# A change to a kernel

A Trainium2 kernel in raw Bass. Each change is traced through the code before it is run; then its result is given, and at the end why.

## The inputs

From the reference program:

~~~python
kernel_name = 'mk_gnn_preln_d4_gnn_r8_2ea745'
~~~

The reference program's inputs, by name, type and shape:

~~~text
x: float32 [12500, 64]
src: int32 [212500]
dst: int32 [212500]
edge_attr_64: float32 [212500, 64]
edge_attr_8: float32 [212500, 8]
edge_type_8: int32 [212500]
L0_gnn_W1: float32 [128, 128]
L0_gnn_b1: float32 [128]
L0_gnn_W2: float32 [128, 128]
L0_gnn_b2: float32 [128]
L0_gnn_W3: float32 [128, 64]
L0_gnn_b3: float32 [64]
L1_gnn_edge_matrix: float32 [8, 4096]
L1_gnn_w_ih: float32 [192, 64]
L1_gnn_w_hh: float32 [192, 64]
L1_gnn_b_ih: float32 [192]
L1_gnn_b_hh: float32 [192]
L2_gnn_pp_W1: float32 [64, 64]
L2_gnn_pp_b1: float32 [64]
L2_gnn_pp_W2: float32 [64, 64]
L2_gnn_pp_b2: float32 [64]
L2_gnn_pi_W1: float32 [128, 64]
L2_gnn_pi_b1: float32 [64]
L2_gnn_pi_W2: float32 [64, 64]
L2_gnn_pi_b2: float32 [64]
L2_gnn_pi_W3: float32 [64, 512]
L2_gnn_ii_W1: float32 [64, 64]
L2_gnn_ii_b1: float32 [64]
L2_gnn_ii_W2: float32 [64, 64]
L2_gnn_ii_b2: float32 [64]
L3_gnn_W1_l: float32 [64, 128]
L3_gnn_b1: float32 [128]
L3_gnn_W1_r: float32 [64, 128]
L3_gnn_W2_l: float32 [128, 64]
L3_gnn_b2: float32 [64]
L3_gnn_W2_r: float32 [128, 64]
~~~

## The kernel

This version passes the check below. Parts that the changes do not touch are left out, as marked.

~~~python
import concourse.bass as bass
from concourse import mybir
from contextlib import ExitStack
F32 = mybir.dt.float32
I32 = mybir.dt.int32
BF16 = mybir.dt.bfloat16
FP16 = mybir.dt.float16
ALU = mybir.AluOpType
ACT = mybir.ActivationFunctionType
AX = mybir.AxisListType
P128 = 128
D = 64
H = 128
NT = 8
NBAS = 8
CE = 512
TL = CE // P128
W = 64
RING = 8
# ... lines 20 to 22 left out
GB = GN // P128
PB = 16
SN = 256
SB = SN // P128
WAIT_TURNS = 5
WN = 4
# ... lines 29 to 34 left out
BS = BD // SUB
# ... lines 36 to 39 left out
EPS = 1e-5
CLIP = 40.0
def build_gnn(nc, t, out, n_nodes, chunks, np_nodes):
    NP, CH = np_nodes, chunks
    ITERS = CH // RING
# ... lines 45 to 62 left out
    with ctx:
# ... lines 64 to 71 left out
        tab_u = dram("tab_u", [NP, D])
        tab_v = dram("tab_v", [NP, D])
# ... lines 74 to 117 left out
        stat = sb("stat", [P128, 4, SB])
# ... lines 119 to 151 left out
        def by_block(tile_):
            return tile_.rearrange("p (k c) -> p k c", k=SB)
# ... lines 154 to 158 left out
        next_h = by_block(node_mem(896, SB * D))
        square = by_block(node_mem(1024, SB * D))
        rows_out = by_block(node_mem(1152, SB * H))
        sum2 = node_mem(12 * CE, SN)
        square2 = by_block(node_mem(12 * CE + SN, SB * D))
# ... lines 164 to 195 left out
        def carve(width):
            first = free_at[0]
# ... lines 198 to 250 left out
        def bank(n):
            return ps[:, n * 512:(n + 1) * 512]
# ... lines 253 to 276 left out
        gru_of = Flow("gru", staged=1, turned=2, lifted=2, formed=3, shaped=3, mixed=2, ordered=20, normed=1, settled=1,
# ... lines 278 to 281 left out
        act_turn = sem("act_turn")
# ... lines 283 to 313 left out
        decoding = sem("decoding")
# ... lines 315 to 361 left out
        def done(g, it, u, back=0):
            return g + it * RING + (u + 1 + RING - back)
        def done2(g, it, u, back=0):
            return g + it * RP + (u + 1 + RP - back)
        def done2_of(n, g, it, u, step, back=0):
            return g * n + it * (RP * n) + (u * n + step + 1 + RP * n - back)
        def done_of(n, g, it, u, step, back=0):
            return g * n + it * (RING * n) + (u * n + step + 1 + RING * n - back)
        PARTS = [(b, min(b + PB, NB)) for b in range(0, NB, PB)]
# ... lines 371 to 380 left out
        def flow_value(flow, name, turn0, g, n=0):
            return (turn0 + g) * flow.adds[name] + (n + 1)
        def wait_flow(eng, flow, name, turn0, g, n=0):
            eng.wait_ge(flow.sems[name], flow_value(flow, name, turn0, g, n))
        def wait_free(eng, flow, turn0, g):
            eng.wait_ge(flow.sems["stored"], (turn0 + g) * flow.adds["stored"] + 16)
        def wait_flow_end(eng, turn, flow, P):
            eng.wait_ge(flow.sems["stored"], P * (SG * flow.adds["stored"]) + 16)
# ... lines 389 to 502 left out
        def _(sp):
# ... lines 504 to 511 left out
            for flow, dst, src in FIRST_STORED:
                sp.dma_start(dst, src).then_inc(flow.sems["stored"], 16)
# ... lines 514 to 523 left out
            def windows(e, rows, table, width, extra, used):
                wait_stores(sp, AFTER[e])
                with sp.Fori(0, P) as p:
# ... lines 527 to 529 left out
                    with sp.Fori(0, ITERS) as it:
                        base = bases_of(mybir.EngineType.SP, it * RING)
                        for u in range(RING):
# ... lines 533 to 537 left out
                            sp.dma_start(mov[rows, u % SL, :].bitcast(I32),
                                         t["dst_row"][:, bass.ds((it * RING + u) * CE, CE)].to_broadcast([D, CE])) \
                              .then_inc(win_loaded[u], 16)
                            sp.dma_start(win[rows, u % SL, 0:width], table[bass.ds(base[u], W), :]) \
# ... lines 542 to 551 left out
            windows(0, slice(D, P128), tab_g, H, [(mov[0:D], t["ea64_T"])], used0)
# ... lines 553 to 560 left out
            for j in range(NG):
                for k in range(GB):
                    rows = slice((j * GB + k) * (P128 * NT), (j * GB + k + 1) * (P128 * NT))
                    sp.wait_ge(msg_settled, j * GB + k + 1)
                    sp.dma_start(tab_msg[rows, :].rearrange("(p t) c -> p (t c)", t=NT), outs[:, k, :]) \
                      .then_inc(stored[k], 16)
            def store_rows(flow, g, turn0, tables, tile_):
                sp.wait_ge(flow.sems["settled"], flow_value(flow, "settled", turn0, g) + (flow is gru_of))
                sp.sem_inc(sp_turn, 1)
                for n, table in enumerate(tables):
                    sp.dma_start(table[bass.ds(g * SN, SN), :].rearrange("(k p) c -> p k c", p=P128),
                                 tile_(g)[:, :, n * D:(n + 1) * D]).then_inc(flow.sems["stored"], 16)
# ... lines 573 to 579 left out
            behind = WAIT_TURNS + 1
            with sp.Fori(0, P) as p:
                turn0 = sp.snap(p * SG)
                groups0 = sp.snap(p * (ITERS - 1))
# ... lines 584 to 588 left out
                def take_starts(g):
                    sp.wait_ge(slots_taken, groups0 + g + 1)
                    sp.sem_inc(sp_turn, 1)
                    sp.dma_start(st_i[:, 0:WN], start_tab[bass.ds(g * GW, GW), :]).then_inc(starts_in, 16)
                    sp.dma_start(st_i[:, WN:WN + 1], start_tab[bass.ds(g * GW + 1, GW), 0:1],
# ... lines 594 to 596 left out
                def load_slots(g, part):
                    firsts = nc.values_load_multi_w_load_instructions(
                        e0_list[:, part * FR:(part + 1) * FR], engines=[mybir.EngineType.SP], min_val=0, max_val=CH * CE,
                        skip_runtime_bounds_check_because="the list holds counts of edges")[1]
                    if part == GW // FR - 1:
                        list_starts(g + 1)
                    for n in range(FR):
                        k = part * FR + n
                        sp.dma_start(wsrc[k:k + 1, :], src_lin[0:1, bass.ds(firsts[n], P128)]).then_inc(slots_in, 16)
                def store_piece(it, m):
                    sp.wait_ge(moved_out, pieces0 + (it - 2) * (GW // 2) + (8 * m + 8 + 2))
                    sp.sem_inc(sp_turn, 1)
                    for part, cols in zip(adj, (slice(0, BC), slice(BC, NBS))):
                        sp.dma_start(part[bass.ds((it - 2) * (SN // SUB) + m, 1)].rearrange("a p b d -> p (a b) d"),
                                     staging[m % 2][:, cols, :]).then_inc(adj_out[m % 2], 16)
                def turn(it, load=True, pieces=True, first_piece=True, uv=True):
                    if load:
                        take_starts(it)
                    for part in range(GW // FR):
                        if load:
# ... lines 617 to 624 stand in the diff
                turn(0, pieces=False, first_piece=False, uv=False)
                turn(1, pieces=False, uv=False)
                with sp.Fori(2, behind) as it:
                    turn(it, uv=False)
                with sp.Fori(behind, ITERS - 1) as it:
                    turn(it)
                turn(ITERS - 1, load=False, first_piece=False)
                for n in range(ITERS - behind, SG):
                    store_rows(gru_of, n, turn0, [tab_u, tab_v], lambda g: rows_out)
# ... lines 634 to 636 left out
            wait_flow_end(sp, sp_turn, gru_of, P)
            with sp.Fori(0, P) as p:
# ... lines 639 to 642 left out
                def load_turn(it, with_nodes):
                    base = bases_of(mybir.EngineType.SP, it * RING)
                    for u in range(RP):
# ... lines 646 to 649 left out
                        for s in range(2):
                            n = it * RING + (u * 2 + s)
                            rows = slice(s * D, (s + 1) * D)
                            sp.dma_start(mov[rows, u, :].bitcast(I32),
                                         t["dst_row"][:, bass.ds(n * CE, CE)].to_broadcast([D, CE])) \
                              .then_inc(pair_loaded[u], 16)
                            sp.dma_start(win[rows, u, rows], tab_v[bass.ds(base[u * 2 + s], W), :]) \
# ... lines 657 to 659 left out
                        if with_nodes and u == 1:
                            store_rows(sum_of, it - (WAIT_TURNS + 3), turn0, [tab_h], h_rows)
# ... lines 662 to 665 left out
                for n in range(ITERS - (WAIT_TURNS + 3), SG):
                    store_rows(sum_of, n, turn0, [tab_h], h_rows)
            wait_flow_end(sp, sp_turn, sum_of, P)
            def load_a(s_, j, c):
                sp.wait_ge(a_used, a_number(s_, j, c) + 1)
                if not isinstance(j, int):
                    sp.sem_inc(sp_turn, 1)
                rows = slice(j * BS, (j + 1) * BS) if isinstance(j, int) else bass.ds(j * BS, BS)
                n = c // (LOADS_A // 2)
                sp.dma_start(a_buf(c), adj[n][rows, :, CUTS[c] - n * BC:CUTS[c + 1] - n * BC, :].rearrange("s p b d -> p s b d")) \
# ... lines 676 to 693 left out
        def _(pool):
# ... lines 695 to 736 left out
            with pool.Fori(0, P) as p:
                g = pool.snap(p * CH)
                first = pool.snap(p * ITERS)
                def load_piece(it):
                    pool.dma_start(piece, t["ea8_T"][:, bass.ds(it * PW, PW)]).then_inc(piece_in, 16)
                def split_piece(it):
                    pool.wait_ge(piece_in, (first + it) * 16 + 16)
                    pool.sem_inc(pool_turn, 1)
                    nc.gpsimd.tensor_copy(piece_parts[0], piece).then_inc(piece_order, 1)
                    pool.wait_ge(piece_order, (first + it) * 4 + 1)
                    nc.gpsimd.tensor_tensor(piece, piece, piece_parts[0], ALU.subtract).then_inc(piece_order, 1)
                    pool.wait_ge(piece_order, (first + it) * 4 + 2)
                    pool.sem_inc(pool_turn, 1)
                    nc.gpsimd.tensor_copy(piece_parts[1], piece).then_inc(piece_order, 1)
                    pool.wait_ge(piece_order, (first + it) * 4 + 3)
                    nc.gpsimd.tensor_tensor(piece_parts[2], piece, piece_parts[1], ALU.subtract).then_inc(piece_order, 1)
                    pool.wait_ge(piece_order, (first + it) * 4 + 4)
# ... lines 754 to 767 left out
                with pool.Fori(0, ITERS) as it:
# ... lines 769 to 774 left out
                    pool.wait_ge(parts_out, (first + it) * 48 + 48)
# ... lines 776 to 806 left out
            wait_flow_end(pool, pool_turn, gru_of, P)
# ... lines 808 to 813 left out
            def gather_rest(s_, table):
                with pool.Fori(0, P) as p:
                    first = pool.snap(p * CH)
                    with pool.Fori(0, RC) as c:
                        pool.wait_ge(rest_listed[s_], (first + c) * 2 + 1)
# ... lines 819 to 827 left out
            with pool.Fori(0, JB) as j:
                load_own(j)
                wait_flow(pool, conv_of, "settled", 0, of_group(j, 1))
# ... lines 831 to 834 left out
        def _(dve):
            for s_, n in ((idx_ready, RING), (selT_built, RING), (sel_built, RING),
                          (agg_added, RING), (hid1_ready, RING), (clipped2, RING),
                          (hid2_ready, RING), (z_done, NBAS * RP), (slots_taken, 1), (sum_order, 5), (gru_of.sems["settled"], 1), (rest_added[0], 1), (rest_added[1], 1)):
# ... lines 839 to 867 left out
            nc.vector.tensor_reduce(out=flag[:, TMP], in_=excess, axis=AX.X, op=ALU.max).then_inc(flagged, 1)
# ... lines 869 to 920 left out
            def set_windows(e, p):
# ... lines 922 to 932 left out
                if e == 2:
                    for s in range(2):
                        rows = slice(s * D, (s + 1) * D)
# ... lines 936 to 952 left out
            def edge_phase(e, make, pieces=None, side=None):
# ... lines 954 to 956 left out
                else:
                    dve.wait_ge(acc_cleared, P * ((e - 1) * SG))
                    dve.sem_inc(dve_turn, 1)
                    wait_flow_end(dve, dve_turn, gru_of, P)
# ... lines 961 to 1106 left out
            def norm_pair(i):
                blocks_i = slice(i * 2 * GB, (i + 1) * 2 * GB)
                rows, to = x[:, blocks_i, :], h[:, blocks_i, :]
                squares = ring_mem[:, 0:2 * GB * D].rearrange("p (k c) -> p k c", k=2 * GB)
                across = [P128, 2 * GB, D]
                total, var, root, step_ = (mean[:, n_ * 2 * GB:(n_ + 1) * 2 * GB] for n_ in range(4))
                order(nc.vector.tensor_reduce(out=total, in_=rows, axis=AX.X, op=ALU.add))
                order(nc.vector.scalar_tensor_tensor(out=to, in0=total.unsqueeze(2).to_broadcast(across),
                                                     scalar=-1.0 / D, in1=rows, op0=ALU.mult, op1=ALU.add))
                order(nc.vector.tensor_tensor(squares, to, to, ALU.mult))
                order(nc.vector.tensor_reduce(out=var, in_=squares, axis=AX.X, op=ALU.add))
                order(nc.vector.tensor_scalar(var, var, 1.0 / D, EPS, ALU.mult, ALU.add))
                order(nc.vector.tensor_scalar(root.bitcast(I32), var.bitcast(I32), 1, None, ALU.logical_shift_right))
                order(nc.vector.tensor_scalar(root.bitcast(I32), root.bitcast(I32), -1.0, float(0x5F3759DF),
                                              ALU.mult, ALU.add))
                for _ in range(3):
                    order(nc.vector.tensor_tensor(step_, var, root, ALU.mult))
                    order(nc.vector.scalar_tensor_tensor(out=step_, in0=step_, scalar=-0.5, in1=root,
                                                         op0=ALU.mult, op1=ALU.mult))
                    order(nc.vector.scalar_tensor_tensor(out=root, in0=step_, scalar=1.5, in1=root,
                                                         op0=ALU.add, op1=ALU.mult))
                nc.vector.scalar_tensor_tensor(out=to, in0=to, scalar=0.0, in1=root.unsqueeze(2).to_broadcast(across),
# ... lines 1129 to 1146 left out
            order(nc.vector.scalar_tensor_tensor(out=step_down, in0=dst_line[:, 1:EW + 1], scalar=0.0, in1=step_down,
                                                 op0=ALU.is_ge, op1=ALU.mult))
            order(nc.vector.tensor_reduce(out=flag[:, UNSORTED], in_=step_down, axis=AX.X, op=ALU.max))
            dve.wait_ge(counts_formed, 2)
            nc.vector.tensor_copy(starts_i, bank(1)[0:NB, 0:P128]).then_inc(laid_out, 1)
            def clear_sums(e, turn0, g):
                cols = acc[0:D, bass.ds(g * SN, SN)]
# ... lines 1154 to 1188 stand in the diff
                v = by_block(bank(1))
                def candidate(g):
                    wait_flow(dve, f, "shaped", t0_, g)
                    clear_sums(1, t0_, g)
                    nc.vector.tensor_tensor(cand, gates[:, :, 0:D], v[:, :, 3 * D:4 * D], ALU.mult) \
                        .then_inc(f.sems["mixed"], 1)
                    wait_flow(dve, f, "mixed", t0_, g)
# ... lines 1196 to 1218 stand in the diff
                def result(g):
                    wait_flow(dve, f, "formed", t0_, g)
                    clear_sums(2, t0_, g)
                    rows = x[:, bass.ds(g * SB, SB), :]
                    nc.vector.scalar_tensor_tensor(out=rows, in0=by_block(bank(7)[:, SN:SN + SB * D]),
                                                   scalar=flag[:, LAST], in1=rows, op0=ALU.mult, op1=ALU.add) \
# ... lines 1225 to 1266 stand in the diff
                    else:
                        dve.wait_ge(hot_built, hots0 + (it - 1) * GW)
                    nc.vector.tensor_copy(codes, bank(1)[:, 0:2 * GW]).then_inc(codes_here, 1)
                def build(u):
                    def hots(it):
                        if u == 0:
                            dve.wait_ge(codes_here, groups0 + it - 1)
# ... lines 1274 to 1283 stand in the diff
                order(nc.vector.tensor_copy(xp_part(q, 0), rows))
                order(nc.vector.tensor_tensor(rows, rows, xp_part(q, 0), ALU.subtract))
                order(nc.vector.tensor_copy(xp_part(q, 1), rows))
                nc.vector.tensor_tensor(xp_part(q, 2), rows, xp_part(q, 1), ALU.subtract).then_inc(split, 1)
            def rest_of_sums(s_, RC):
                order(nc.vector.memset(flag[:, AT], 0.0))
                with dve.Fori(0, P) as p:
                    set_windows(3 + s_, p)
                    first = dve.snap(p * CH)
                    with dve.Fori(0, RC) as c:
                        base = bases_of(mybir.EngineType.DVE, c, 1)
                        dve.wait_ge(rest_added[s_], first + c + 1)
                        nc.vector.tensor_scalar(idx[:, 0, :], src_i[:, bass.ds(c * TL, TL)], 0.0, None, ALU.add) \
                            .then_inc(rest_listed[s_], 1)
                        nc.vector.tensor_tensor(sel_r, rel[:, bass.ds(c * TL, TL)].unsqueeze(2).to_broadcast([P128, TL, W]),
                                                iota_w[:, :].unsqueeze(1).to_broadcast([P128, TL, W]), ALU.is_equal) \
                            .then_inc(rest_listed[s_], 1)
                        dve.wait_ge(rest_summed[s_], first + c + 1)
# ... lines 1302 to 1304 left out
            def sum_block(s_, j, even):
                n0 = 5 * JB * s_
                def after(n):
                    dve.wait_ge(sum_order, 5 * j + (n0 + 5 + n))
# ... lines 1309 to 1311 left out
                after(1)
                nc.vector.tensor_tensor(sum_b, sum_b, bank(6 + even)[0:D, :], ALU.add).then_inc(sum_order, 1)
                after(2)
                nc.vector.tensor_tensor(sum_b, sum_b, bank(4 + even)[0:D, :], ALU.add).then_inc(sum_order, 1)
                after(3)
# ... lines 1317 to 1319 left out
                after(4)
                nc.vector.tensor_scalar(cols, cols, flag[0:D, KEEP], None, ALU.mult).then_inc(sum_order, 1)
            def hidden(j, half_):
                f, g = conv_of, of_group(j, half_)
                left = by_block(bank(1)[:, 0:SB * H])
# ... lines 1325 to 1330 left out
            def rows_q(j, half_):
                f, g = conv_of, of_group(j, half_)
                q = by_block(bank(3)[:, 0:SB * H])
                wait_flow(dve, f, "formed", 0, g, 1)
                wait_free(dve, f, 0, g)
                nc.vector.tensor_copy(rows_o, q[:, :, 0:D]).then_inc(f.sems["ordered"], 1)
                rows = x[:, bass.ds(g * SB, SB), :]
                nc.vector.tensor_tensor(rows, rows, q[:, :, D:2 * D], ALU.add)
# ... lines 1339 to 1345 left out
                nc.vector.tensor_tensor(q_three[:, :, 2 * D:3 * D], left_q, q_three[:, :, D:2 * D], ALU.subtract) \
                    .then_inc(f.sems["settled"], 1)
            def result(j, half_):
# ... lines 1349 to 1356 left out
                ins.then_inc(f.sems["settled"], 1)
            edge_phase(1, plain(1, row_i), gru_pieces, adjacency)
            order(nc.vector.tensor_tensor(flag[:, SPILLS], flag[:, UNSORTED], flag[:, IS_BAD], ALU.max))
            nc.vector.scalar_tensor_tensor(out=flag[0:GW, SPILLS], in0=most, scalar=float(P128), in1=flag[0:GW, SPILLS],
# ... lines 1361 to 1391 left out
        def _(act):
# ... lines 1393 to 1397 left out
            for name, first, last in ((x_ahead, 0, ahead), (x_loaded, ahead, NB))[:1 + (ahead < NB)]:
                act.dma_start(x[:, first:last, :],
                              t["x"][first * P128:last * P128, :].rearrange("(b p) c -> p b c", p=P128)).then_inc(name, 16)
            act.preload_act_table_set("sqrt_and_others")
            def square(q):
                part = slice(*PARTS[q])
                act.wait_ge(first_centred, q + 1)
                nc.scalar.activation(squares_nb[:, part], h[:, part], ACT.Square).then_inc(first_squared, 1)
            def root(q):
                part = slice(*PARTS[q])
# ... lines 1408 to 1410 left out
            def lift_first(j):
# ... lines 1412 to 1414 left out
                nc.scalar.activation(hT[0:D, j % 2, :], bank(j % 2)[0:D, :], ACT.Copy).then_inc(first_lifted, 1)
            def copy_rows(j):
# ... lines 1417 to 1419 left out
                nc.scalar.activation(outs[:, j % GB, :], bank(2 + j % GB), ACT.Copy).then_inc(act_copied, 1)
            act.wait_ge(consts, N_CONSTS)
            for q in range(min(2, len(PARTS))):
                square(q)
            root(0)
            act.wait_ge(bias_rt, 48)
            for j in range(NG):
                q, n = j // GB, j % GB
                lift_first(j)
                if n == 0 and q + 2 < len(PARTS):
                    square(q + 2)
                if n == 1 and q + 1 < len(PARTS):
                    root(q + 1)
# ... lines 1433 to 1438 left out
            with act.Fori(0, P) as p:
# ... lines 1440 to 1456 left out
                def move(it, u, _):
                    act.wait_ge(hid_summed, done(g, it, u))
                    act.wait_ge(agg_done, done(g, it, u, 2))
                    nc.scalar.activation(moved[:, u % 2, :], bank(4 + u % 2)[:, 0:W], ACT.Copy).then_inc(hid_moved, 1)
                chunk_loop(act, [(6, move), (2, soften_size), (4, soften(clipped2, softened2, soft2))])
            def lift_rows(j):
                act.wait_ge(rows_turned, j + 1)
                nc.scalar.activation(hT[0:D, j % 2, :], bank(2 + j % 2)[0:D, :], ACT.Copy).then_inc(rows_lifted, 1)
            lift_rows(0)
            lift_rows(1)
            for j in range(NG):
                for k in range(GB):
                    act.wait_ge(msg_formed, j * GB + k + 1)
                    act.wait_ge(stored[k], j * 16 + stores_by("T1", k))
                    nc.scalar.activation(outs[:, k, :], bank(4 + k), ACT.Copy).then_inc(msg_settled, 1)
                if j + 2 < NG:
                    lift_rows(j + 2)
            for q in range(SRC_ROUNDS):
                act.wait_ge(src_turned, q + 1)
                cols = min(512, EW - q * 512)
                nc.scalar.activation(src_t[:, q * 512:q * 512 + cols], bank((2, 3, 0)[q % 3])[:, 0:cols], ACT.Copy) \
# ... lines 1478 to 1481 left out
            def take_sums(flow, ga, turn0, g, rows, to, with_h):
                chunks = g * RING + WAIT_TURNS * RING if not isinstance(g, int) or (g + WAIT_TURNS) * RING < CH else CH
                act.wait_ge(agg_added, ga + (chunks + RING))
                act.sem_inc(act_turn, 1)
                if with_h:
                    nc.scalar.activation(own_h, h[:, bass.ds(g * SB, SB), :], ACT.Copy)
                nc.scalar.activation(to[0:rows, :], acc[0:rows, bass.ds(g * SN, SN)], ACT.Copy) \
                    .then_inc(flow.sems["staged"], 1)
            def taken(flow, name, turn0, g):
                wait_flow(act, flow, name, turn0, g)
                act.sem_inc(act_turn, 1)
            def gru_chain(ga, turn0, g, move):
                f = gru_of
                move(0)
                take_sums(f, ga, turn0, g, D, own_sum, True)
                wait_flow(act, f, "turned", turn0, g)
                nc.scalar.activation(hT[0:D, 0, 0:SN], bank(0)[0:D, 0:SN], ACT.Copy).then_inc(f.sems["lifted"], 1)
# ... lines 1499 to 1516 stand in the diff
                turn0 = act.snap(p * SG)
                hots0 = act.snap(p * (WG * GW))
                stores0 = act.snap(p * (WG * 64))
                def move_windows(it):
                    def move(u):
                        for n in range(SW // 2):
                            i = u * (SW // 2) + n
                            m, at_ = i // 8, i % 8
                            act.wait_ge(hot_used, hots0 + (it - 2) * GW + (2 * i + 2 + HOTS))
                            act.sem_inc(act_turn, 1)
                            if at_ == 0:
                                act.wait_ge(adj_out[m % 2], stores0 + (it - 2) * 64 + (m // 2 * 32 + 16))
                                act.sem_inc(act_turn, 1)
                            pair_ = ps[:, (4 + i % 2 * 2) * 512:(6 + i % 2 * 2) * 512].rearrange("p (w c) -> p w c", w=2)
                            nc.scalar.activation(
                                staging[m % 2][:, :, at_ * 2 * WN:(at_ + 1) * 2 * WN].rearrange("p b (w d) -> p w b d", w=2),
                                pair_[:, :, 0:CW].rearrange("p w (b d) -> p w b d", d=WN), ACT.Copy).then_inc(moved_out, 1)
                    return move
                with act.Fori(2, WAIT_TURNS + 1) as it:
                    move = move_windows(it)
                    for u in range(RING):
                        move(u)
# ... lines 1539 to 1542 left out
            wait_adj(act, act_turn, P)
            act.preload_act_table_set("exp_and_others")
            with act.Fori(0, P) as p:
                g = act.snap(p * PAIRS)
                ga = act.snap((P * 2 + p) * CH)
                def move_inter(it, u, _):
                    act.wait_ge(inter_done, done2(g, it, u))
                    act.wait_ge(z_done, done2_of(NBAS, g, it, u, NBAS - 1, 2 * NBAS))
                    for s in range(2):
                        for h_ in range(2):
                            ins = nc.scalar.activation(inter[h_ * D:(h_ + 1) * D, u % 2, s, :],
                                                       bank(u % 2)[s * D:(s + 1) * D, :], ACT.Copy)
# ... lines 1555 to 1559 left out
                def move_tan(it, u, _):
                    act.wait_ge(tan_turned, done2(g, it, u))
                    act.wait_ge(agg_done, done(ga, it, 2 * u + 1, 4))
                    nc.scalar.activation(tan[:, u % 2], bank(5).rearrange("p (k c) -> p k c", k=TL), ACT.Copy) \
# ... lines 1564 to 1568 left out
            wait_flow_end(act, act_turn, sum_of, P)
            f = conv_of
            with act.Fori(0, SG2) as g:
                wait_flow(act, f, "turned", 0, g)
                nc.scalar.activation(hT[0:D, 0, 0:SN], bank(0)[0:D, 0:SN], ACT.Copy).then_inc(f.sems["lifted"], 1)
                wait_flow(act, f, "formed", 0, g)
                nc.scalar.activation(self_part, by_block(bank(1)[:, SB * H:2 * SB * H]), ACT.Copy) \
# ... lines 1576 to 1579 left out
                nc.scalar.activation(tT[:, 0, 0:SN], bank(2)[:, 0:SN], ACT.Copy).then_inc(f.sems["lifted"], 1)
                taken(conv_of, "settled", 0, g)
# ... lines 1582 to 1584 left out
            with act.Fori(0, SG2) as g:
                taken(out_of, "settled", 0, g)
# ... lines 1587 to 1589 left out
        def _(pe):
# ... lines 1591 to 1634 left out
            for flow, _, _ in FIRST_STORED:
                pe.wait_ge(flow.sems["stored"], 16)
# ... lines 1637 to 1734 left out
            def gru_pieces(turn0, groups0):
                f = gru_of
                def turn_own(g):
                    wait_flow(pe, f, "staged", turn0, g)
                    pe.sem_inc(pe_turn, 1)
                    pe.wait_ge(f.sems["settled"], (turn0 + g) + 1)
# ... lines 1741 to 1744 left out
                def gru(g):
                    wait_flow(pe, f, "lifted", turn0, g)
                    pe.wait_ge(codes_here, groups0 + (g + WAIT_TURNS) if not isinstance(g, int) or g + WAIT_TURNS < ITERS - 1
                               else groups0 + (ITERS - 1))
# ... lines 1749 to 1753 left out
                    last.then_inc(f.sems["formed"], 1)
                def turn_next(g):
                    wait_flow(pe, f, "normed", turn0, g)
                    pe.sem_inc(pe_turn, 1)
                    for k in range(SB):
                        last = nc.tensor.transpose(bank(0)[0:D, k * P128:(k + 1) * P128], next_h[:, k, :], ident[:, :])
                    last.then_inc(f.sems["turned"], 1)
                def pp1(g):
                    wait_flow(pe, f, "lifted", turn0, g, 1)
                    mm(bank(0)[0:D, SN:2 * SN], w_pp1[:, :], hT[0:D + 1, 1, 0:SN], start=True, stop=True) \
                        .then_inc(f.sems["formed"], 1)
                def rows_uv(g):
                    wait_flow(pe, f, "shaped", turn0, g, 2)
                    for k in range(SB):
# ... lines 1768 to 1774 stand in the diff
                pairs0 = pe.snap(p * (WG * GW // 2))
                def turn_codes(it):
                    pe.wait_ge(codes_laid, groups0 + it)
                    pe.sem_inc(pe_turn, 1)
                    for n, of in enumerate((lo_f, code_f)):
                        last = nc.tensor.transpose(bank(1)[:, n * GW:(n + 1) * GW], of, ident[0:GW, 0:GW])
                    last.then_inc(codes_turned, 1)
                def form(u):
                    def windows(it):
                        for w in range(u * SW, (u + 1) * SW):
                            pe.wait_ge(hot_built, hots0 + (it - 2) * GW + (w + 1))
                            if w % 2 == 0:
                                pe.wait_ge(moved_out, pairs0 + (it - 2) * (GW // 2) + (w // 2 + 1))
                            mm(bank(4 + w % 4)[:, 0:CW], hot_lo[w % HOTS], hot_hi[w % HOTS], start=True, stop=True) \
                                .then_inc(hot_used, 1)
# ... lines 1790 to 1796 stand in the diff
                ga = pe.snap((P * 2 + p) * CH)
                turn0 = pe.snap(p * SG)
                here = gathered_here(2, p)
                def inter_stage(it, u, _):
                    pe.wait_ge(selT_built, gs + it * RP + (u + 1 + RING))
                    pe.wait_ge(inter_moved, done2(g, it, u, 2))
# ... lines 1803 to 1839 left out
                def result2(g):
# ... lines 1841 to 1844 left out
                    last.then_inc(sum_of.sems["formed"], 1)
# ... lines 1846 to 1851 left out
            def turn_own(j, half_):
# ... lines 1853 to 1858 left out
            def conv1(j, half_):
# ... lines 1860 to 1868 left out
                last.then_inc(f.sems["formed"], 1)
# ... lines 1870 to 1876 left out
            def conv2(j, half_):
# ... lines 1878 to 1883 left out
                last.then_inc(f.sems["formed"], 1)
# ... lines 1885 to 1892 left out
            def sum_rest(s_, RC):
                with pe.Fori(0, P) as p:
                    first = pe.snap(p * CH)
                    with pe.Fori(0, RC) as c:
                        pe.wait_ge(rest_in[s_], (first + c) * (16 * TL) + 16 * TL)
                        pe.wait_ge(rest_listed[s_], (first + c) * 2 + 2)
# ... lines 1899 to 1942 left out
def lay_out(i, RNG=RING):
# ... lines 1944 to 1960 left out
    first = np.concatenate([a["dst"][::CE], np.zeros(chunks - len(a["dst"][::CE]), a["dst"].dtype)])
# ... lines 1962 to 1994 left out
~~~

## The check

Each version is built for the chip and then run in the instruction-level simulator with its race detector on. The run must end, and the outputs must be finite and agree with the reference within bounds. A version can fail by a data race, a semaphore race, a deadlock, NaN or inf, wrong values, a read of memory that it has not written, or a refusal by the build. The simulator fills memory that was never written with NaN and refuses most reads of bytes that still belong to an earlier tile.

## Change 1, to the kernel above

~~~diff
--- before.py
+++ after.py
@@ -617,8 +617,8 @@
                             load_slots(it, part)
                         if pieces and part in (0, 2, 4):
                             store_piece(it, part // 2 + 1)
-                        if uv and part == 5:
-                            store_rows(gru_of, it - behind, turn0, [tab_u, tab_v], lambda g: rows_out)
+                    if uv:
+                        store_rows(gru_of, it - behind, turn0, [tab_u, tab_v], lambda g: rows_out)
                     if first_piece:
                         store_piece(it + 1, 0)
                 list_starts(0)
@@ -1154,35 +1154,48 @@
                 nc.vector.tensor_scalar(cols, cols, flag[0:D, KEEP], None, ALU.mult).then_inc(acc_cleared, 1)
             def turn_base(e, p):
                 return dve.snap(p * SG)
-            def norm_group(flow, turn0, g, first, to, squares):
+            running = []
+            def advance():
+                if running and next(running[0], "over") == "over":
+                    running.pop()
+            def finish_running():
+                while running:
+                    advance()
+            def begin(chain, alone):
+                finish_running()
+                running.append(chain)
+                advance()
+                if alone:
+                    finish_running()
+            def norm_group(flow, turn0, g, first, to, squares, done_as):
                 ordered = flow.sems["ordered"]
                 n = [first]
                 def after(ins):
                     ins.then_inc(ordered, 1)
+                    yield
                     dve.wait_ge(ordered, flow_value(flow, "ordered", turn0, g, n[0]))
                     n[0] += 1
                 rows = x[:, bass.ds(g * SB, SB), :]
                 small = [P128, SB, D]
                 dve.sem_inc(dve_turn, 1)
-                after(nc.vector.tensor_reduce(out=stat[:, 0, :], in_=rows, axis=AX.X, op=ALU.add))
-                after(nc.vector.scalar_tensor_tensor(out=to, in0=stat[:, 0, :].unsqueeze(2).to_broadcast(small),
-                                                     scalar=-1.0 / D, in1=rows, op0=ALU.mult, op1=ALU.add))
-                after(nc.vector.tensor_tensor(squares, to, to, ALU.mult))
-                after(nc.vector.tensor_reduce(out=stat[:, 1, :], in_=squares, axis=AX.X, op=ALU.add))
-                after(nc.vector.tensor_scalar(stat[:, 1, :], stat[:, 1, :], 1.0 / D, EPS, ALU.mult, ALU.add))
+                yield from after(nc.vector.tensor_reduce(out=stat[:, 0, :], in_=rows, axis=AX.X, op=ALU.add))
+                yield from after(nc.vector.scalar_tensor_tensor(out=to, in0=stat[:, 0, :].unsqueeze(2).to_broadcast(small),
+                                                                scalar=-1.0 / D, in1=rows, op0=ALU.mult, op1=ALU.add))
+                yield from after(nc.vector.tensor_tensor(squares, to, to, ALU.mult))
+                yield from after(nc.vector.tensor_reduce(out=stat[:, 1, :], in_=squares, axis=AX.X, op=ALU.add))
+                yield from after(nc.vector.tensor_scalar(stat[:, 1, :], stat[:, 1, :], 1.0 / D, EPS, ALU.mult, ALU.add))
                 var, root, step_ = (stat[:, n_, :] for n_ in (1, 2, 3))
-                after(nc.vector.tensor_scalar(root.bitcast(I32), var.bitcast(I32), 1, None, ALU.logical_shift_right))
-                after(nc.vector.tensor_scalar(root.bitcast(I32), root.bitcast(I32), -1.0, float(0x5F3759DF),
-                                              ALU.mult, ALU.add))
+                yield from after(nc.vector.tensor_scalar(root.bitcast(I32), var.bitcast(I32), 1, None, ALU.logical_shift_right))
+                yield from after(nc.vector.tensor_scalar(root.bitcast(I32), root.bitcast(I32), -1.0, float(0x5F3759DF),
+                                                         ALU.mult, ALU.add))
                 for _ in range(3):
-                    after(nc.vector.tensor_tensor(step_, var, root, ALU.mult))
-                    after(nc.vector.scalar_tensor_tensor(out=step_, in0=step_, scalar=-0.5, in1=root,
-                                                         op0=ALU.mult, op1=ALU.mult))
-                    after(nc.vector.scalar_tensor_tensor(out=root, in0=step_, scalar=1.5, in1=root,
-                                                         op0=ALU.add, op1=ALU.mult))
-                return nc.vector.scalar_tensor_tensor(out=to, in0=to, scalar=0.0,
-                                                      in1=root.unsqueeze(2).to_broadcast(small),
-                                                      op0=ALU.max, op1=ALU.mult)
+                    yield from after(nc.vector.tensor_tensor(step_, var, root, ALU.mult))
+                    yield from after(nc.vector.scalar_tensor_tensor(out=step_, in0=step_, scalar=-0.5, in1=root,
+                                                                    op0=ALU.mult, op1=ALU.mult))
+                    yield from after(nc.vector.scalar_tensor_tensor(out=root, in0=step_, scalar=1.5, in1=root,
+                                                                    op0=ALU.add, op1=ALU.mult))
+                nc.vector.scalar_tensor_tensor(out=to, in0=to, scalar=0.0, in1=root.unsqueeze(2).to_broadcast(small),
+                                               op0=ALU.max, op1=ALU.mult).then_inc(flow.sems[done_as], 1)
             def gru_pieces(p):
                 t0_ = turn_base(1, p)
                 f = gru_of
@@ -1196,23 +1209,25 @@
                     nc.vector.tensor_tensor(cand, cand, v[:, :, 2 * D:3 * D], ALU.add).then_inc(f.sems["mixed"], 1)
                 def update(g):
                     wait_flow(dve, f, "shaped", t0_, g, 1)
+                    begin(updating(g), isinstance(g, int))
+                def updating(g):
                     nc.vector.tensor_tensor(delta, h[:, bass.ds(g * SB, SB), :], cand, ALU.subtract) \
                         .then_inc(f.sems["ordered"], 1)
+                    yield
                     wait_flow(dve, f, "ordered", t0_, g, 0)
                     nc.vector.tensor_tensor(delta, delta, gates[:, :, D:2 * D], ALU.mult).then_inc(f.sems["ordered"], 1)
+                    yield
                     wait_flow(dve, f, "ordered", t0_, g, 1)
                     nc.vector.tensor_tensor(delta, delta, cand, ALU.add).then_inc(f.sems["ordered"], 1)
+                    yield
                     wait_flow(dve, f, "ordered", t0_, g, 2)
                     rows = x[:, bass.ds(g * SB, SB), :]
                     nc.vector.scalar_tensor_tensor(out=rows, in0=delta, scalar=flag[:, LAST], in1=rows,
                                                    op0=ALU.mult, op1=ALU.add).then_inc(f.sems["ordered"], 1)
+                    yield
                     wait_flow(dve, f, "ordered", t0_, g, 3)
-                    norm_group(f, t0_, g, 4, next_h, square).then_inc(f.sems["normed"], 1)
-                def rows_uv(g):
-                    wait_flow(dve, f, "formed", t0_, g, 2)
-                    wait_free(dve, f, t0_, g)
-                    nc.vector.tensor_copy(rows_out, by_block(bank(0)[:, 0:SB * H])).then_inc(f.sems["settled"], 1)
-                return [(2, candidate), (3, update), (7, rows_uv)]
+                    yield from norm_group(f, t0_, g, 4, next_h, square, "normed")
+                return [(3, candidate), (4, update), (RING, lambda g: finish_running())]
             def sum_pieces(p):
                 t0_ = turn_base(2, p)
                 f = sum_of
@@ -1225,42 +1240,47 @@
                         .then_inc(f.sems["ordered"], 1)
                     wait_flow(dve, f, "ordered", t0_, g, 0)
                 def norm3(g):
-                    norm_group(f, t0_, g, 1, h[:, bass.ds(g * SB, SB), :], square2).then_inc(f.sems["settled"], 1)
+                    begin(norm_group(f, t0_, g, 1, h[:, bass.ds(g * SB, SB), :], square2, "settled"), True)
                 return [(2, result), (3, norm3)]
             def adjacency(p):
                 groups0 = dve.snap(p * (ITERS - 1))
                 hots0 = dve.snap(p * (WG * GW))
                 def decode(it):
-                    def after(n):
-                        dve.wait_ge(decoding, (groups0 + it) * 6 + (n - 5))
                     dve.wait_ge(slots_in, (groups0 + it) * (16 * GW))
                     dve.sem_inc(dve_turn, 1)
                     dve.wait_ge(starts_in, (groups0 + it) * 32)
                     dve.sem_inc(dve_turn, 1)
+                    begin(decoding_of(it), isinstance(it, int) and it < 2)
+                def decoding_of(it):
+                    def after(n):
+                        yield
+                        dve.wait_ge(decoding, (groups0 + it) * 6 + (n - 5))
                     nc.vector.tensor_copy(at_f.bitcast(I32), wsrc)
                     nc.vector.tensor_copy(st_f, st_i).then_inc(slots_taken, 1)
+                    yield
                     dve.wait_ge(slots_taken, (groups0 + it) + 1)
                     nc.vector.tensor_scalar(lo_f.bitcast(I32), at_f.bitcast(I32), P128 - 1, None, ALU.bitwise_and)
                     nc.vector.tensor_scalar(code_f.bitcast(I32), at_f.bitcast(I32), 7, 2, ALU.logical_shift_right,
                                             ALU.logical_shift_left).then_inc(decoding, 1)
-                    after(0)
+                    yield from after(0)
                     nc.vector.tensor_copy(lo_f, lo_f.bitcast(I32))
                     nc.vector.tensor_copy(code_f, code_f.bitcast(I32))
                     nc.vector.tensor_scalar(ends, st_f[:, 1:WN + 1], st_f[:, 0:1], None, ALU.subtract).then_inc(decoding, 1)
-                    after(1)
+                    yield from after(1)
                     nc.vector.tensor_scalar(at_f, slot_f, ends[:, 0:1], None, ALU.is_ge)
                     nc.vector.tensor_tensor(most, most, ends[:, WN - 1:WN], ALU.max)
                     nc.vector.tensor_scalar(none_f, slot_f, ends[:, WN - 1:WN], 1000.0, ALU.is_ge, ALU.mult) \
                         .then_inc(decoding, 1)
                     for n in range(1, WN - 1):
-                        after(n + 1)
+                        yield from after(n + 1)
                         nc.vector.scalar_tensor_tensor(out=at_f, in0=slot_f, scalar=ends[:, n:n + 1], in1=at_f,
                                                        op0=ALU.is_ge, op1=ALU.add).then_inc(decoding, 1)
-                    after(WN)
+                    yield from after(WN)
                     nc.vector.tensor_tensor(at_f, at_f, none_f, ALU.add).then_inc(decoding, 1)
-                    after(WN + 1)
+                    yield from after(WN + 1)
                     nc.vector.tensor_tensor(code_f, code_f, at_f, ALU.add).then_inc(codes_laid, 1)
                 def take_codes(it):
+                    finish_running()
                     dve.wait_ge(codes_turned, groups0 + it)
                     if isinstance(it, int):
                         dve.wait_ge(hot_used, hots0 + HOTS)
@@ -1274,10 +1294,12 @@
                         for w in range(u * SW, (u + 1) * SW):
                             dve.wait_ge(hot_used, hots0 + (it - 2) * GW + (w + 1))
                             nc.vector.tensor_scalar(hot_lo[w % HOTS], iota_h[:, 0:P128], codes[:, w:w + 1], None, ALU.is_equal)
+                            advance()
                             nc.vector.tensor_scalar(hot_hi[w % HOTS], iota_h[:, 0:CW], codes[:, GW + w:GW + w + 1], None, ALU.is_equal) \
                                 .then_inc(hot_built, 1)
+                            advance()
                     return hots
-                return [(1, 4, False, decode), (1, RING, False, take_codes), *((2, u, True, build(u)) for u in range(RING))]
+                return [(1, 3, False, decode), (1, RING, False, take_codes), *((2, u, True, build(u)) for u in range(RING))]
             def split_h(q):
                 b0, b1 = q * XB, min((q + 1) * XB, NBS)
                 rows = h[:, b0:b1, :]
@@ -1499,18 +1521,22 @@
                 move(1)
                 wait_flow(act, f, "formed", turn0, g)
                 nc.scalar.activation(gates, by_block(bank(1))[:, :, 0:2 * D], ACT.Sigmoid).then_inc(f.sems["shaped"], 1)
+                move(2)
                 wait_flow(act, f, "mixed", turn0, g, 1)
                 nc.scalar.activation(cand, cand, ACT.Tanh).then_inc(f.sems["shaped"], 1)
-                move(2)
                 move(3)
                 move(4)
+                move(5)
                 wait_flow(act, f, "turned", turn0, g, 1)
                 nc.scalar.activation(hT[0:D, 1, 0:SN], bank(0)[0:D, 0:SN], ACT.Copy).then_inc(f.sems["lifted"], 1)
-                move(5)
+                move(6)
                 wait_flow(act, f, "formed", turn0, g, 1)
                 nc.scalar.activation(tT[0:D, 0, 0:SN], bank(0)[0:D, SN:2 * SN], ACT.Tanh).then_inc(f.sems["shaped"], 1)
-                move(6)
                 move(7)
+                wait_flow(act, f, "formed", turn0, g, 2)
+                wait_free(act, f, turn0, g)
+                act.sem_inc(act_turn, 1)
+                nc.scalar.activation(rows_out, by_block(bank(0)[:, 0:SB * H]), ACT.Copy).then_inc(f.sems["settled"], 1)
             wait_stores(act, None)
             with act.Fori(0, P) as p:
                 ga = sums_whole(1, p)
@@ -1768,7 +1794,7 @@
                         last = mm(bank(0)[:, k * H:(k + 1) * H], tT[0:D + 1, 0, k * P128:(k + 1) * P128],
                                   w_uv[:, :], start=True, stop=True)
                     last.then_inc(f.sems["formed"], 1)
-                return [(1, turn_own), (2, gru), (5, turn_next), (6, pp1), (7, rows_uv)]
+                return [(1, turn_own), (2, gru), (6, turn_next), (7, pp1), (RING, rows_uv)]
             with pe.Fori(0, P) as p:
                 groups0 = pe.snap(p * (ITERS - 1))
                 hots0 = pe.snap(p * (WG * GW))
@@ -1790,7 +1816,7 @@
                     return windows
                 chunk_loop(pe, [(3, sum_stage(1, p, D, lambda u: gat(1, u), gathered_here(1, p), (2, 3)))],
                            nodes=(WAIT_TURNS + 1, gru_pieces(pe.snap(p * SG), groups0)),
-                           side=[(1, 6, False, turn_codes), *((2, u, True, form(u)) for u in range(RING))])
+                           side=[(1, 5, False, turn_codes), *((2, u, True, form(u)) for u in range(RING))])
             with pe.Fori(0, P) as p:
                 g = pe.snap(p * PAIRS)
                 gs = pe.snap(p * PAIRS + P * CH)
~~~

### Trace

1. Hunks in order.
 - SP `turn`: `store_rows(gru_of, ...)` moves from part 5 to after all parts. Touches `rows_out`, `tab_u`/`tab_v`, `settled`, `stored`.
 - DVE `running`/`advance`/`begin`: `norm_group` becomes a generator over `stat`, `to`, `squares`, `ordered`, with the last increment named by `done_as`.
 - DVE `updating` is a generator. DVE `rows_uv` is removed. Slots become candidate 3, update 4, finish at RING.
 - `norm3` runs its generator at once.
 - `decode` becomes a generator, slot 4 to 3, and `take_codes` first finishes whatever runs.
 - `build`: one `advance()` after each hot operation.
 - ACT: moves shift by one, and the copy bank 0 to `rows_out` is now on ACT and increments `settled`.
 - PE: turn_next 5 to 6, pp1 6 to 7, rows_uv 7 to RING, turn_codes 6 to 5.

2. Do the generators emit everything with the right counts? `updating` increments `ordered` four times with waits n = 0..3. `norm_group` starts at `first` = 4 and has 5 + 2 + 9 = 16 `after` calls, so n = 4..19. The total is 20, equal to `ordered=20`. In `yield from after(...)` the argument is evaluated first, so the instruction issues, then comes the yield, then the wait just before the dependent instruction. Each RAW inside the chain keeps its wait. For `sum_of` the first is 1, and `norm3` passes `alone=True`, so the order is as before.

3. Can a chain stay open across a loop body? SN = 256 and WN = 4 fit GW = 64, SW = 8 and 32 pairs per group (`8 * m + 8 + 2` with m = 3 gives 34, that is 32 plus two initial). That gives 16 advances per slot. Decode has 1 + 6 = 7 yields and ends within build(3). `updating` has 20 yields: 16 advances in slot 4, 4 in slot 5, so `normed` is issued near w = 41. With an int g (tail turns) `alone` finishes it inline; decode at it < 2, without builds, is inline too. `take_codes` and the RING entry finish any remainder. `begin` finishes decode before update starts. No chain is lost or emitted twice.

4. Interleaving with `hot_lo`/`hot_hi`: `hot_lo` has no increment of its own and relies on the later `hot_hi`. An advance now stands between them. DVE is a strict FIFO by the Trainium skill's TensorE page, and the inserted instruction touches other named buffers. The `hot_used` wait is still before both. `hot_built` still follows both writes.

5. Does PE overwrite bank 1 too early? turn_codes writes `bank(1)[:, 0:2 * GW]` at slot 5, after `codes_laid`. The readers of the gru result in that bank are the ACT sigmoid (before `shaped`) and DVE `candidate` at slot 3. If decode begins before candidate within slot 3, its first segment ends at `slots_taken`; the remaining segments come from build(3)'s advances or the finish at slot 4. Should build(3) precede candidate, `codes_laid` could go first. That node-against-build order sits in omitted lines. Evidence from ACT: `move(0)`, staged, wait turned, `move(1)`. If PE's form(1) preceded turn_own at slot 1, w = 15 would need `moved_out` 8, i.e. six pairs moved, with only four moved while ACT waits for that transpose; the base would hang. So PE nodes precede builds in a slot, and DVE appears to use the same pattern. Further, `update` at slot 4 waits for `shaped` 1, which follows `mixed` 1, and PE form(4) waits for hots of slot 4. Bank 1 is thus free by turn_codes under that order.

6. Next gru write of bank 1: `pe.wait_ge(codes_here, ...)` is unchanged, and `take_codes` stays at RING. That access remains ordered.

7. Deadlock among ACT, PE and DVE, middle turn it = 10, g = 4. Form(u) at w = 8u+7 needs pairs up to 4u+1 moved, which lies within move(u).
 - Slot 2 gru comes after form(1); ACT has done move(1) before waiting for `formed` 0.
 - Candidate at slot 3 comes after build(2). The sigmoid is already out, and ACT then does move(2), whose hots come from build(2), done before candidate. ACT then waits for `mixed` 1, which DVE gives in slot 3.
 - Update at slot 4: tanh needs only that.
 - turn_next at slot 6 comes after form(5), which needs move(5) pairs 20 and 21; ACT does move(5) before waiting for `turned` 1. `normed` comes at w about 41, before PE's slot 6, and DVE's builds there wait for earlier `hot_used`.
 - pp1 at slot 7 comes after form(6); ACT does move(6) first.
 - rows_uv at RING comes after form(7); ACT does tanh then move(7) before waiting for `formed` 2. PE's wait for `shaped` 2 is met before move(7).
 No cycle appears.

8. SP: in turn it, `store_piece(it, 3)` waits for the last pair, move(7). `store_rows` then waits for `settled`, the next ACT action. `store_piece(it + 1, 0)` belongs to turn it+1. ACT's `wait_free` for g needs the first 16 plus 32 per turn, and row g-1 was stored at the end of the previous SP turn. First trip it = 6 gives g = 0, where `stored` 16 comes from FIRST_STORED. The last turn, ITERS - 1, stores g = ITERS - 7+... corrected: ITERS - 1 - 6 = ITERS - 7, and the tail starts at ITERS - 6. No gap. Slots for turn it+1 are still loaded before the decode that uses them.

9. Semaphore `settled` now has a DVE initial increment and ACT increments. Is a wait ambiguous? The DVE one stands at the start of its program; ACT's first comes after `agg_added`, `mixed` and more DVE increments. PE waits for turn0+g+1 in turn_own after `staged`, and SP for turn0+g+2. One producer for each value, in order.

10. Bank 0: rows_uv writes the whole bank after `shaped` 2, when ACT's reads of both halves are issued and complete. ACT reads it after `formed` 2, and turn_own(g+1) waits for `settled` from that very read. DVE no longer touches bank 0. Copy from PSUM to SBUF on ACT is legal, and the Trainium skill's ScalarE page says copy is in every table set.

11. Buffers: `gates`, `cand` and `delta` are read by updating(g) until `normed`; ACT rewrites `gates` only after `turned` 1 of g. `next_h` is read by PE before `turned` 1, and DVE rewrites it one turn later. `clear_sums(1, ...)` still comes after `shaped`, past the staging copy. `lo_f`/`code_f` are now live while the norm runs; their carving is partly omitted, so overlap with `square` or `next_h` cannot be tested.

12. Node position RING: `chunk_loop` is omitted. Side entries already used RING; whether node entries at RING are emitted cannot be read. If dropped, `formed` 2 never comes and ACT hangs. That stays a residual risk, not a finding.

13. Weighing: counts, waits and the engine cycle all close. The riskiest new access is ACT's copy of bank 0 into `rows_out`, closed by `wait_flow(act, f, "formed", turn0, g, 2)`, `wait_free` and PE's `settled` wait. The forecast is a pass, with the hidden treatment of RING (hang) and hidden aliasing as the remaining doubts.

Verdict before the run: it passes the check (chance of passing: 83 in 100).

### Result

The version passed the check. It also gave the right result on a Trainium2 chip.

## Why change 1 passed

A near version deadlocked:

~~~text
DeadlockException: Deadlock detected!
simulate(): machine quiescent with 5 timeline(s) still parked — deadlock:
  Core 0: PE waits for DVE, DVE waits for PE.
  The program has branches, so an instruction said to be still to come may never run.
  Core 0: PE is stuck at I-13822 (EventSemaphore, just before kernel.py:1805): codes_laid (Sem179) is 0 and must be >= 1. DVE I-5675 (TensorTensor, kernel.py:1280) would add 1, but comes 26 instructions after I-5624, where DVE is stuck; 2 more instructions would add to it.
[cut]
~~~

From that version to this one:

~~~diff
--- before.py
+++ after.py
@@ -1162,8 +1162,10 @@
                 while running:
                     advance()
-            def begin(chain):
+            def begin(chain, alone):
                 finish_running()
                 running.append(chain)
                 advance()
+                if alone:
+                    finish_running()
             def norm_group(flow, turn0, g, first, to, squares, done_as):
                 ordered = flow.sems["ordered"]
@@ -1208,5 +1210,5 @@
                 def update(g):
                     wait_flow(dve, f, "shaped", t0_, g, 1)
-                    begin(updating(g))
+                    begin(updating(g), isinstance(g, int))
                 def updating(g):
                     nc.vector.tensor_tensor(delta, h[:, bass.ds(g * SB, SB), :], cand, ALU.subtract) \
@@ -1239,6 +1241,5 @@
                     wait_flow(dve, f, "ordered", t0_, g, 0)
                 def norm3(g):
-                    begin(norm_group(f, t0_, g, 1, h[:, bass.ds(g * SB, SB), :], square2, "settled"))
-                    finish_running()
+                    begin(norm_group(f, t0_, g, 1, h[:, bass.ds(g * SB, SB), :], square2, "settled"), True)
                 return [(2, result), (3, norm3)]
             def adjacency(p):
@@ -1250,5 +1251,5 @@
                     dve.wait_ge(starts_in, (groups0 + it) * 32)
                     dve.sem_inc(dve_turn, 1)
-                    begin(decoding_of(it))
+                    begin(decoding_of(it), isinstance(it, int) and it < 2)
                 def decoding_of(it):
                     def after(n):
~~~

The easiest place to break is the first decodes. `decoding_of` now issues one piece per `advance()`, and in the middle of a turn, after the first call in decode's own `begin`, those calls sit only in `build(u)`, whose side entries have offset 2 against decode's 1, and in the `begin` of `update`, whose node turns start later still. So the decode at it = 1 has neither to drive it. What completes it in place is `begin(decoding_of(it), isinstance(it, int) and it < 2)`, with `if alone:` and `finish_running()` in `begin`.

The near version lacks both parts. Its chain issues one piece and is suspended until a later `finish_running()`, likely the one in `take_codes` at RING. PE reaches `turn_codes` at slot 5 and waits on `codes_laid`, value `groups0 + it`. The message shows 0 where 1 is needed, which fits p = 0, it = 1. The missing increment, I-5675, is 26 instructions after I-5624, where DVE is stuck. DVE waits for PE there, likely for edge work that PE does after `turn_codes`; the printed part of the message does not name that semaphore.

In later turns the builds supply 16 advances per slot, enough for decode's 7 yields. The same argument in `update` covers turns with a constant g; no run shows its absence failing.

The rule, from code and message: an instruction in a suspended chain must be issued before its engine's next wait that depends on it.

The trace in hindsight. Step 3 decided it: it recounted the yields and saw that "decode at it < 2, without builds, is inline too". It did not say that PE would otherwise hang, and step 13 ranked the `rows_out` copy as riskiest instead.

False parts: step 5, "w = 15 would need `moved_out` 8": the wait stands only at even w, so it is w = 14. Its deduction survives, since six pairs are needed and four are moved. Step 7 repeats the slip with "at w = 8u+7": the wait stands at w = 8u+6, and the pairs it names are right. Step 10, "rows_uv writes the whole bank": it writes 2 × 128 = 256 of 512 columns.

Steps 5, 11 and 12 rested on omitted lines. The pass settles RING for node entries and shows no slot-order hang; hidden aliasing showed no race or wrong value.

To carry over. When a chain is split into pieces issued from another stage's loop, check the turns in which that stage does not run, such as the first ones, and find the line that issues the rest before the engine next waits on a consumer of the chain.
